# A change to a kernel

A Trainium2 kernel in raw Bass. Each change is traced through the code before it is run; then its result is given, and at the end why.

## The inputs

From the reference program:

~~~python
kernel_name = 'mk_seq_preln_d2_jaxref_r8_10c911'
~~~

The reference program's inputs, by name, type and shape:

~~~text
L0_attn_x: float32 [16, 512, 128]
L0_attn_Wq: float32 [128, 128]
L0_attn_Wk: float32 [128, 128]
L0_attn_Wv: float32 [128, 128]
L0_ffn_w_gate: int32 [384, 128]
L0_ffn_w_up: int32 [384, 128]
L0_ffn_w_down: int32 [128, 384]
L1_attn_mask: int32 [2, 256]
L1_attn_Wq: float32 [128, 128]
L1_attn_Wk: float32 [128, 128]
L1_attn_Wv: float32 [128, 128]
L1_attn_gq: float32 [8]
L1_attn_bq: float32 [8]
L1_attn_gk: float32 [8]
L1_attn_bk: float32 [8]
L1_attn_Wo: float32 [128, 128]
L1_attn_bo: float32 [128]
L1_ffn_norm_w: float32 [128]
L1_ffn_router_w: float32 [128, 8]
L1_ffn_w1: float32 [8, 128, 256]
L1_ffn_w3: float32 [8, 128, 256]
L1_ffn_w2: float32 [8, 256, 128]
~~~

## The kernel

This version passes the check below. Parts that the changes do not touch are left out, as marked.

~~~python
from contextlib import ExitStack
import concourse.bass as bass
from concourse import mybir
F32 = mybir.dt.float32
BF16 = mybir.dt.bfloat16
I32 = mybir.dt.int32
U32 = mybir.dt.uint32
ALU = mybir.AluOpType
ACT = mybir.ActivationFunctionType
X_AXIS = mybir.AxisListType.X
P = 128
BATCHES, SEQ, DIM = 16, 512, 128
TILES = SEQ // P
HEADS, HD = 16, 8
QUADS = HEADS // 4
STEPS = BATCHES * QUADS
SLOT = 64
MCOL = 48
HIDDEN = 384
EXPERTS, FF, LOOPS = 8, 256, 2
NEG = -1e30
RSQRT_SEED = float(0x5F3759DF)
def at_least(eng, sem, count, most=None):
    if isinstance(count, int):
        if most is not None:
            count = min(count, most)
        if count <= 0:
            return
    eng.wait_ge(sem, count)
def within(v, end):
    return not isinstance(v, int) or 0 <= v < end
class Chain:
    def __init__(self, eng, sem, start):
        self.eng, self.sem, self.start, self.n = eng, sem, start, 0
    def link(self, ins):
        self.n += 1
        ins.then_inc(self.sem, 1)
        self.eng.wait_ge(self.sem, self.start + self.n)
RSQRT_LINKS = 9
def rsqrt_seed(c, y, v):
    c.link(c.eng.tensor_scalar(y.bitcast(I32), v.bitcast(I32), -0.5, RSQRT_SEED, ALU.mult, ALU.add))
def newton(c, y, v, t):
    e = c.eng
    c.link(e.tensor_tensor(t, y, y, ALU.mult))
    c.link(e.scalar_tensor_tensor(t, v, -0.5, t, ALU.mult, ALU.mult))
    return e.scalar_tensor_tensor(y, t, 1.5, y, ALU.add, ALU.mult)
def rsqrt(c, y, v, t):
    rsqrt_seed(c, y, v)
    for k in range(2):
        c.link(newton(c, y, v, t))
    return newton(c, y, v, t)
MOMENT_LINKS = 4
LN_LINKS = MOMENT_LINKS + 1 + RSQRT_LINKS + 1
def tile_of(t, i):
    return t[:, bass.ds(i, 1), :].rearrange("p a d -> p (a d)")
class Norm:
    def __init__(self, sb):
        self.stats = sb("stats", [P, TILES, 6], F32)
        self.mean = sb("mean", [P, TILES], F32)
        self.diff = sb("diff", [P, TILES], F32)
        self.m2 = sb("m2", [P, TILES], F32)
# ... lines 62 to 72 stand in the diff
        c.link(e.tensor_tensor(self.diff[:, :], even, odd, ALU.subtract))
        e.tensor_scalar(self.mean[:, :], self.mean[:, :], 0.5, None, ALU.mult)
# ... lines 75 to 89 stand in the diff
        rawi = ctx.enter_context(nc.sbuf_tensor("rawi", [P, len(ints), P], I32))
        rawf = ctx.enter_context(nc.sbuf_tensor("rawf", [P, len(ints), P], F32))
        ps = ctx.enter_context(nc.psum_tensor("ps_setup", [P, 2, 512], F32))
        def sem(name):
            return ctx.enter_context(nc.semaphore(name))
        x_in, w_in, small_in, const, scaled, turned, taken = (
            sem(s) for s in ("x_in", "w_in", "small_in", "const", "scaled", "turned", "taken"))
        n_mats = len(mats) + len(ints)
        dests = [d for d, _ in mats] + [d for d, _ in ints]
        block = ctx.enter_context(nc.Block())
        @block.sync
        def _(sp):
            for k, (_, src) in enumerate(mats):
                sp.dma_start(raw[:, k, :], src).then_inc(w_in, 16)
            for k, (_, src) in enumerate(ints):
                sp.dma_start(rawi[:, k, :], src).then_inc(w_in, 16)
# ... lines 106 to 109 left out
        def _(act):
            for dst, src in w["small"]:
                act.dma_start(dst, src).then_inc(small_in, 16)
            act.wait_ge(small_in, 16 * len(w["small"]))
        @block.gpsimd
        def _(pool):
            for m in (w["ident"], w["identb"], w["mask_qk"], w["mask_kq"]):
                last = pool.memset(m[:, :], 0.0)
            last.then_inc(const, 1)
            pool.wait_ge(const, 1)
            for m in (w["ident"], w["identb"]):
                last = pool.affine_select(out=m[:, :], in_=m[:, :], compare_op=ALU.not_equal, fill=1.0, base=0,
                                          pattern=[[-1, P]], channel_multiplier=1)
            last.then_inc(const, 1)
# ... lines 124 to 133 left out
        def _(pe):
            pe.wait_ge(const, 2)
            pe.wait_ge(w_in, 16 * n_mats)
            for k in range(n_mats):
# ... lines 138 to 141 left out
                src = raw[:, k, :] if k < len(mats) else rawf[:, k - len(mats), :]
                pe.transpose(ps[:, k % 2, 0:P], src, w["ident"][:, :]).then_inc(turned, 1)
        @block.vector
        def _(dve):
            dve.wait_ge(w_in, 16 * n_mats)
            dve.tensor_scalar(rawf[:, :, :], rawi[:, :, :], 1.0 / 127.0, None, ALU.mult).then_inc(scaled, 1)
            for k, dst in enumerate(dests):
                dve.wait_ge(turned, k + 1)
                dve.tensor_copy(dst, ps[:, k % 2, 0:P]).then_inc(taken, 1)
            dve.wait_ge(taken, n_mats)
def attention(nc, tag, x, w, causal):
    scale = 1.0 if causal else float(DIM) ** -0.5
    with ExitStack() as ctx:
# ... lines 155 to 158 left out
        ps = ctx.enter_context(nc.psum_tensor(tag + "ps", [P, 8, 512], F32))
        S1, S2, T, O, OX, A = (0, 1), (2, 3), 4, 5, 6, 7
        psT = ps[:, T, :].bitcast(BF16).rearrange("p (a t) -> p a t", a=2)
        psOX = ps[:, OX, :].rearrange("p (t j c) -> p t j c", t=TILES, j=4)
        psA = ps[:, A, :]
        norm = Norm(sb)
        xn = sb("xn", [P, TILES, DIM], F32)
        xnT = sb("xnT", [P, SEQ], F32)
        qk = sb("qk", [P, 2, SEQ], F32)
        rest = sb("rest", [P, 2, SEQ], F32)
        parts = sb("parts", [P, 2, 2, TILES, HEADS, SLOT], BF16)
        vv = sb("vv", [P, 2, TILES, HEADS, 32], F32)
        KT = sb("KT", [P, 4, 2, SEQ], BF16)
        Q1 = sb("Q1", [P, 2, 4, SEQ], BF16)
        Q2 = sb("Q2", [P, 2, 4, SEQ], BF16)
# ... lines 174 to 179 left out
        ao = sb("ao", [P, 2, TILES, DIM], F32)
        if causal:
            gsum = sb("gsum", [P, 2 * TILES * HEADS], F32)
            gvar = sb("gvar", [P, 2 * TILES * HEADS], F32)
            grs = sb("grs", [P, 2 * TILES * HEADS], F32)
            gtmp = sb("gtmp", [P, 2 * TILES * HEADS], F32)
# ... lines 186 to 189 left out
        xn_ready = sem("xn_ready")
        a_made = sem("a_made")
        a_used = sem("a_used")
        h_cast, m_cast, parts_ready = sem("h_cast"), sem("m_cast"), sem("parts_ready")
        rest_m, rest_l = sem("rest_m"), sem("rest_l")
        t1_made, t1_used = sem("t1_made"), sem("t1_used")
        t2_made, t2_used = sem("t2_made"), sem("t2_used")
        s1_made, s1_used = sem("s1_made"), sem("s1_used")
        s2_made, exp_done = sem("s2_made"), sem("exp_done")
# ... lines 199 to 201 left out
        ln_chain, fin_chain, m_chain = sem("ln_chain"), sem("fin_chain"), sem("m_chain")
        if causal:
            head_chain, pool_chain = sem("head_chain"), sem("pool_chain")
            mean_ready, centred, squared, rstd_ready, qk_ready = (
                sem(s) for s in ("mean_ready", "centred", "squared", "rstd_ready", "qk_ready"))
            g_made, g_used = sem("g_made"), sem("g_used")
        FILLS = 4
        HEAD_LINKS = 3 + RSQRT_LINKS
        POOL_LINKS = 2
        ALL_FILLS = FILLS * BATCHES
        def run(eng, step):
            for n in range(-6, 8):
                step(n // 8, n % 8)
            with eng.Fori(1, STEPS // 8 - 1) as g:
                for r in range(8):
                    step(g, r)
            for n in range(STEPS - 8, STEPS + 5):
                step(n // 8, n % 8)
        def width(i):
            return P * (i + 1) if causal else SEQ
        def first(i):
            return P * i if causal else 0
        block = ctx.enter_context(nc.Block())
        @block.tensor
        def _(pe):
            pe.wait_ge(zeroed, 2)
            def step(g, r):
                n, b, qd = 8 * g + r, 2 * g + r // 4, r % 4
                def s1(u):
                    j, i = u // 4, u % 4
                    if u % 8 == 0:
                        at_least(pe, t1_used, 2 * n + 1 + u // 8)
                    at_least(pe, s1_used, 16 * n + u - 1)
                    mm = pe.matmul(ps[:, S1[u % 2], 0:width(i)], Q1[:, r % 2, j, i * P:(i + 1) * P],
                                   KT[:, r % 4, j // 2, 0:width(i)], start=True, stop=not causal)
                    if causal:
# ... lines 238 to 240 left out
                def s2(u):
                    j, i = u // 4, u % 4
                    if u == 0:
                        at_least(pe, t2_used, n - 1)
                    at_least(pe, exp_done, 16 * (n - 2) + u - 1)
                    mm = pe.matmul(ps[:, S2[u % 2], first(i):SEQ], KT[:, (r - 2) % 4, j // 2, i * P:(i + 1) * P],
                                   Q2[:, r % 2, j, first(i):SEQ], start=True, stop=not causal)
                    if causal:
                        mm = pe.matmul(ps[:, S2[u % 2], i * P:(i + 1) * P], w["identb"][:, :],
                                       w["mask_kq"][:, :], start=False, stop=True)
                    mm.then_inc(s2_made, 1)
                def av(k):
                    kt, j = k // 4, k % 4
                    if k == 0:
                        at_least(pe, exp_done, 16 * (n - 2))
                        at_least(pe, ot_ready, n - 3)
                        if (r - 3) % 4 == 0:
                            at_least(pe, a_used, FILLS * (2 * g + (r - 3) // 4 + 1))
# ... lines 259 to 264 left out
                def t1(pair, k):
                    if k == 0:
                        at_least(pe, t1_used, 2 * (n + 1) + pair)
                        at_least(pe, t2_used, n - 1 + pair, STEPS)
                        if pair == 0 and (r + 1) % 4 == 0:
                            at_least(pe, parts_ready, 2 * (2 * g + (r + 1) // 4 + 1))
                    par, q0 = ((r + 1) // 4) % 2, 4 * ((r + 1) % 4) + 2 * pair
                    which = 1 - k // 2
# ... lines 273 to 279 stand in the diff
                        at_least(pe, m_ready, n)
                        at_least(pe, t1_used, 2 * (n + 1) + 1, 2 * STEPS)
                        at_least(pe, t2_used, n - 1)
                    par, q0 = ((r - 1) // 4) % 2, 4 * ((r - 1) % 4) + 2 * (k // 2)
# ... lines 284 to 290 stand in the diff
                    at_least(pe, fin_chain, 2 * (n - 4))
                    for t in range(TILES):
                        mm = pe.transpose(ps[:, OX, t * P:(t + 1) * P], OT[:, r % 2, t * P:(t + 1) * P],
                                          w["ident"][:, :])
                    mm.then_inc(ox_made, 1)
                def bank_a(batch, k, src, weights):
                    at_least(pe, a_used, FILLS * batch + k)
                    if causal and k == 3:
                        at_least(pe, g_used, 2 * (b - 1), 2 * BATCHES)
                    for t in range(TILES):
                        if weights is None:
                            mm = pe.transpose(psA[:, t * P:(t + 1) * P], src[:, t, :], w["ident"][:, :])
                        else:
                            mm = pe.matmul(psA[:, t * P:(t + 1) * P], src[:, t * P:(t + 1) * P], weights[:, :],
                                           start=True, stop=True)
                    mm.then_inc(a_made, 1)
                for u in range(16):
                    if within(n, STEPS):
                        s1(u)
                    if within(n - 2, STEPS):
                        s2(u)
# ... lines 312 to 323 stand in the diff
                        if u == 0:
                            at_least(pe, fin_chain, 8 * (b - 1))
                            at_least(pe, a_used, FILLS * (b + 1) + 3, ALL_FILLS)
                            for t in range(TILES):
                                mm = pe.transpose(psA[:, t * P:(t + 1) * P], ao[:, (r // 4) % 2, t, :],
                                                  w["ident"][:, :])
                            mm.then_inc(g_made, 1)
                        if u == 4:
# ... lines 332 to 336 left out
                    if qd == 3 and within(b + 1, BATCHES) and u == 1:
                        bank_a(b + 1, 3, xnT, w["wv"])
                    if qd == 3 and within(b + 2, BATCHES):
                        if u == 5:
                            at_least(pe, xn_ready, b + 3)
                            bank_a(b + 2, 0, xn, None)
                        if u == 9:
                            bank_a(b + 2, 1, xnT, w["wq"])
                        if u == 12:
                            bank_a(b + 2, 2, xnT, w["wk"])
            run(pe, step)
        @block.scalar
        def _(act):
            act.wait_ge(zeroed, 2)
# ... lines 351 to 363 stand in the diff
                    at_least(act, av_done, n - 3)
                    at_least(act, ox_made, n - 5)
                    act.activation(OT[:, r % 2, :], ps[:, O, :], ACT.Copy).then_inc(ot_ready, 1)
                for u in range(16):
                    if within(n - 2, STEPS):
                        j, i = u // 4, u % 4
                        if u == 0:
                            at_least(act, av_done, n - 3)
# ... lines 372 to 400 stand in the diff
                            act.activation(vv[:, 1 - par, :, :, 0:HD].rearrange("p t h e -> p (t h) e"),
                                           psA.rearrange("p (g e) -> p g e", e=HD), ACT.Copy).then_inc(a_used, 1)
                    if qd == 3 and within(b + 2, BATCHES):
                        for k, u0, dst in ((0, 6, xnT[:, :]), (1, 10, qk[:, 0, :]), (2, 13, qk[:, 1, :])):
                            if u == u0:
                                at_least(act, a_made, FILLS * (b + 2) + k + 1)
                                act.activation(dst, psA, ACT.Copy).then_inc(a_used, 1)
            run(act, step)
        @block.vector
        def _(dve):
            dve.memset(Q1[:, :, :, :].rearrange("p a j t -> p (a j t)").bitcast(U32), 0)
            dve.memset(Q2[:, :, :, :].rearrange("p a j t -> p (a j t)").bitcast(U32), 0)
            dve.memset(vv[:, :, :, :, :], 0.0).then_inc(vv_zeroed, 1)
            dve.wait_ge(vv_zeroed, 1)
            dve.memset(vv[:, :, :, :, HD], 1.0).then_inc(zeroed, 1)
            dve.wait_ge(zeroed, 2)
# ... lines 417 to 427 stand in the diff
                        if u == 0:
                            at_least(dve, m_ready, n - 1)
# ... lines 430 to 444 stand in the diff
                        c.link(dve.reciprocal(rec[:, :, :], psOX[:, :, :, HD]))
# ... lines 446 to 495 stand in the diff
            pool.memset(parts[:, :, :, :, :, :].rearrange("p a q t h c -> p (a q t h c)").bitcast(U32), 0)\
                .then_inc(parts_zeroed, 1)
            pool.memset(nought[:, :, :], 0.0)
            pool.wait_ge(parts_zeroed, 1)
            for a in range(2):
                ones = parts[:, a, 1, :, :, MCOL:MCOL + 3].rearrange("p t h c -> p (t h) c")
                last = pool.memset(ones, 1.0)
            last.then_inc(zeroed, 1)
            pool.wait_ge(zeroed, 2)
            def step(g, r):
                n, b, qd = 8 * g + r, 2 * g + r // 4, r % 4
                par = (r // 4) % 2
                now = parts[:, 1 - par, :, :, :, :].rearrange("p a t h (s e) -> p a (t h) s e", e=HD)
                groups = qk[:, :, :].rearrange("p a (g e) -> p (a g) e", e=HD)
                c = Chain(pool, pool_chain, POOL_LINKS * (b + 1)) if causal else None
                def each_head(t):
                    return t[:, :].unsqueeze(2).to_broadcast([P, 2 * TILES * HEADS, HD])
                def each_group(t, a):
                    return t[:, a, :].unsqueeze(1).to_broadcast([P, TILES * HEADS, HD])
                def halves(t, a):
                    return t[:, a, :].rearrange("p (g e) -> p g e", e=HD)
                if causal and within(b + 1, BATCHES):
# ... lines 518 to 527 stand in the diff
                        for a in range(2):
                            last = pool.tensor_tensor(halves(qk, a), halves(qk, a), each_group(w["offset"], a), ALU.add)
                        last.then_inc(qk_ready, 1)
                if qd == 2 and within(b + 1, BATCHES):
                    at_least(pool, h_cast, 3 * (b + 2))
                    for a in range(2):
                        last = pool.tensor_tensor(halves(rest, a), halves(qk, a), now[:, a, :, 0, :], ALU.subtract)
                    last.then_inc(rest_m, 1)
                    at_least(pool, m_cast, 2 * (b + 2))
                    for a, place in ((0, 3), (1, 1)):
                        last = pool.tensor_tensor(halves(rest, a), halves(rest, a), now[:, a, :, place, :], ALU.subtract)
                    last.then_inc(rest_l, 1)
                if within(n, STEPS):
                    c = Chain(pool, m_chain, 4 * n)
                    cols = parts[:, par, 0, :, 4 * qd:4 * qd + 4, :]
                    value = nmax[:, r % 2, :, :]
                    at_least(pool, s1_used, 16 * (n + 1))
                    for k in range(3):
                        part = pool.tensor_tensor(cols[:, :, :, MCOL + k], value, nought[:, :, :], ALU.add)
                        if k == 2:
                            part.then_inc(m_ready, 1)
                            break
                        c.link(part)
# ... lines 551 to 553 left out
def swiglu_int(nc, x, w):
    CH = HIDDEN // P
    with ExitStack() as ctx:
# ... lines 557 to 560 left out
        ps = ctx.enter_context(nc.psum_tensor("ffn_ps", [P, 8, 512], F32))
        T, G, U, D = 0, (1, 2), (3, 4), (5, 6)
        norm = Norm(sb)
        xn = sb("xn", [P, TILES, DIM], F32)
# ... lines 565 to 567 left out
        xn_ready, t_made, t_used = sem("xn_ready"), sem("t_made"), sem("t_used")
        g_made, sg_ready, h_ready = sem("g_made"), sem("sg_ready"), sem("h_ready")
        d_made, x_added, ln_chain = sem("d_made"), sem("x_added"), sem("ln_chain")
        def run(eng, step):
            for b in range(-2, 2):
                step(b // 2, b % 2)
            with eng.Fori(1, BATCHES // 2 - 1) as g:
                for r in range(2):
                    step(g, r)
            for b in range(BATCHES - 2, BATCHES + 1):
# ... lines 578 to 580 left out
        def _(pe):
            def step(g, r):
                b = 2 * g + r
                for c in range(CH):
                    if within(b, BATCHES):
# ... lines 586 to 592 left out
                    if c == 0 and within(b - 1, BATCHES):
# ... lines 594 to 600 left out
                    if c == 1 and within(b + 1, BATCHES):
                        at_least(pe, xn_ready, b + 2)
                        at_least(pe, t_used, b + 1)
                        for t in range(TILES):
                            mm = pe.transpose(ps[:, T, t * P:(t + 1) * P], xn[:, t, :], w["ident"][:, :])
# ... lines 606 to 608 left out
        def _(act):
            def step(g, r):
                b = 2 * g + r
                for c in range(CH):
                    if within(b, BATCHES):
# ... lines 614 to 617 left out
                    if c == 1 and within(b + 1, BATCHES):
                        at_least(act, t_made, b + 2)
                        at_least(act, g_made, CH * b)
                        act.activation(xnT[:, 1 - r, :], ps[:, T, :], ACT.Copy).then_inc(t_used, 1)
            run(act, step)
        @block.vector
        def _(dve):
            def step(g, r):
                b = 2 * g + r
                if within(b + 1, BATCHES):
                    c = Chain(dve, ln_chain, LN_LINKS * (b + 1))
                    at_least(dve, t_made, b + 1)
                    norm.layernorm(c, lambda i: xn[:, i, :], x, b + 1).then_inc(xn_ready, 1)
                for c in range(CH):
                    if within(b, BATCHES):
# ... lines 633 to 636 left out
                        dve.tensor_tensor(hT[:, r, c, :], ps[:, U[k], :], sg[:, k, :], ALU.mult).then_inc(h_ready, 1)
                    if c == 1 and within(b - 1, BATCHES):
                        at_least(dve, d_made, b)
                        xs = x[:, bass.ds(4 * (b - 1), TILES), :]
                        dve.tensor_tensor(xs, xs, ps[:, D[1 - r], :].rearrange("p (t d) -> p t d", d=DIM), ALU.add)\
                           .then_inc(x_added, 1)
            run(dve, step)
def experts(nc, x, z, w, tri, ins, out):
    HB = BATCHES // 2
    HT = HB * TILES
    CAP = (HT + 1) * P
    SLOT_TILES = 2 * HT + EXPERTS
    ITERS = HB // 2
    IT = HT // ITERS
    TPI = SLOT_TILES // ITERS
    UNITS = 2 * LOOPS
    RING = 6
    LAG = 3
    assert TPI % RING == 0 and TPI % 2 == 0
    with ExitStack() as ctx:
# ... lines 657 to 662 left out
        ps = ctx.enter_context(nc.psum_tensor("moe_ps", [P, 8, 512], F32))
        GU, X, H, Y, T, R = (0, 1), 2, 3, 4, 5, 7
        psT = ps[:, T:T + 2, :].rearrange("p a n -> p (a n)")
# ... lines 666 to 682 left out
        mean, diff, m2, var, rstd, tmp, ms = (
            sb(name, [P, IT], F32) for name in ("mean", "diff", "m2", "var", "rstd", "rtmp", "ms"))
        yg = sb("yg", [P, 2, IT, DIM], F32)
        zn = sb("zn", [P, IT, DIM], F32)
        xn = sb("xn", [P, IT, DIM], F32)
        xnT = sb("xnT", [P, IT * P], F32)
        lg, sh, sh2, pr, key, at = (
            sb(name, [P, IT, EXPERTS], F32) for name in ("lg", "sh", "sh2", "pr", "key", "at"))
        mx, tot, both, best = (sb(name, [P, IT], F32) for name in ("mx", "tot", "both", "best"))
# ... lines 692 to 712 left out
        pair = sb("pair", [P, EXPERTS, EXPERTS], F32)
# ... lines 714 to 733 left out
        gat_ready, xn_ready, t_made, t_used = sem("gat_ready"), sem("xn_ready"), sem("t_made"), sem("t_used")
# ... lines 735 to 739 left out
        def run(ph, eng, step):
            step(0)
            with eng.Fori(1, ITERS - 1) as j:
# ... lines 743 to 774 left out
        def _(pe):
            pe.wait_ge(const, 3)
            pe.wait_ge(w_in, 16 * (2 + EXPERTS))
            for ph in range(-1, UNITS + 1):
                expert = {}
                def load(j, i):
                    unit, at = (ph, TPI * j + i - 1) if ph < UNITS else (ph - 1, SLOT_TILES + i - 1)
                    return pe.value_load(expert_of[0:1, unit % 2, bass.ds(LAG + at, 1)],
# ... lines 783 to 814 left out
                def step(j):
                    for i in range(TPI):
                        if 0 <= ph < UNITS:
                            tile(j, i)
                        for stage in stages(ph, j, i) if ph + 1 < UNITS else []:
                            q = ITERS * (ph + 1) + j
                            if stage == 10:
                                at_least(pe, xn_ready, q + 1)
                                at_least(pe, t_used, 2 * q)
                                for t in range(IT):
                                    mm = pe.transpose(psT[:, t * P:(t + 1) * P], xn[:, t, :], w["ident"][:, :])
# ... lines 826 to 834 left out
                            if stage == 14:
                                at_least(pe, sel_ready, q + 1)
                                pe.matmul(psK, upper[:, :], selb[:, :, :], start=True, stop=False)
                                for t in range(IT):
                                    mm = pe.matmul(psK[:, t + 1:, :], ones[:, :],
                                                   selb[:, t, :].unsqueeze(1).to_broadcast([P, IT - t, EXPERTS]),
# ... lines 841 to 848 left out
        def _(act):
            for ph in range(-1, UNITS + 1):
                def tile(j, i):
                    n, end = SLOT_TILES * ph + TPI * j + i, SLOT_TILES * UNITS
                    if within(n, end):
                        at_least(act, x_turned, n + 1)
                        at_least(act, gu_made, n - 1)
                        act.activation(xinT[:, i % 2, :], ps[:, X, 0:P], ACT.Copy, scale=w["norm_w"][:, 0:1])\
# ... lines 857 to 861 left out
                    if within(n - 2, end):
                        at_least(act, h_turned, n - 1)
                        at_least(act, y_made, n - 4)
                        act.activation(hT[:, i % 2, :], ps[:, H, 0:FF], ACT.Copy).then_inc(h_copied, 1)
# ... lines 866 to 875 left out
                def step(j):
                    for i in range(TPI):
                        if 0 <= ph < UNITS:
                            tile(j, i)
                        for stage in stages(ph, j, i) if ph + 1 < UNITS else []:
                            q = ITERS * (ph + 1) + j
                            if stage == 10:
                                at_least(act, r_made, q)
                                for a in range(2):
                                    at_least(act, t_made, 2 * q + a + 1)
                                    act.activation(xnT[:, 4 * P * a:4 * P * (a + 1)], ps[:, T + a, :], ACT.Copy,
# ... lines 887 to 909 left out
        def _(pool):
# ... lines 911 to 919 left out
            for ph in range(-1, UNITS + 1):
# ... lines 921 to 926 left out
                def gather(j):
# ... lines 928 to 930 left out
                    pool.tensor_tensor(spare[:, 0:1], nought[:, 0:1], nought[:, 0:1], ALU.add).then_inc(gather_go, 1)
# ... lines 932 to 936 left out
                def scatter(j):
# ... lines 938 to 940 left out
                    pool.tensor_tensor(spare[:, 1:2], nought[:, 0:1], nought[:, 0:1], ALU.add).then_inc(scatter_go, 1)
                    for k in range(2):
                        for t in range(IT):
                            pool.indirect_dma_start(rows_in[(ph + 1) % 2],
                                                    bass.IndirectOffsetOnAxis(ap=scat_idx[:, k, t:t + 1], axis=0),
                                                    xn[:, t, :], None).then_inc(scattered, 16)
# ... lines 947 to 955 left out
        def _(dve):
# ... lines 957 to 964 left out
            def side_links(ph):
                if ph + 1 >= UNITS:
                    return 2
                return (2 if ph >= 1 else LN_LINKS + 1) + MOMENT_LINKS + 2 + RSQRT_LINKS + 1 + 20
            for ph in range(-1, UNITS + 1):
                half = (ph + 1) % 2
                links_before = ITERS * sum(side_links(k) for k in range(-1, ph))
                def tile(j, i):
                    n, end = SLOT_TILES * ph + TPI * j + i, SLOT_TILES * UNITS
                    if within(n - 1, end):
# ... lines 975 to 977 left out
                        dve.tensor_tensor(h[:, k, :], ps[:, GU[k], FF:2 * FF], sg[:, k, :], ALU.mult).then_inc(h_ready, 1)
# ... lines 979 to 987 left out
                def gather_index(j):
                    dve.tensor_scalar(gval[:, :, :], keep_w[:, half, :, tiles_at(j)], 1.0, None, ALU.mult)
                    dve.tensor_copy(gat_idx[:, :, :], keep_at[:, half, :, tiles_at(j)]).then_inc(gat_ready, 1)
                    at_least(dve, gat_ready, ITERS * (ph - 1) + j + 1)
                def add_rows(c, j, k, t0):
                    for t in range(t0, t0 + IT // 2):
                        old = tile_of(z, HT * half + IT * j + t) if k == 0 else zn[:, t, :]
                        last = dve.scalar_tensor_tensor(zn[:, t, :], yg[:, k, t, :], gval[:, k, t:t + 1], old,
                                                        ALU.mult, ALU.add)
                    return last
                def bn(src):
                    for t in range(IT):
                        last = dve.bn_stats(stats[:, t, :], src(t))
                    return last
                def moments(c):
                    even, odd = stats[:, :, 1], stats[:, :, 4]
                    dve.tensor_tensor(mean[:, :], even, odd, ALU.add)
                    dve.tensor_tensor(m2[:, :], stats[:, :, 2], stats[:, :, 5], ALU.add)
                    c.link(dve.tensor_tensor(diff[:, :], even, odd, ALU.subtract))
                    dve.tensor_scalar(mean[:, :], mean[:, :], 0.5, None, ALU.mult)
                    dve.tensor_scalar(m2[:, :], m2[:, :], 1.0 / DIM, None, ALU.mult)
                    c.link(dve.scalar_tensor_tensor(diff[:, :], diff[:, :], 0.25, diff[:, :], ALU.mult, ALU.mult))
                    c.link(dve.tensor_tensor(var[:, :], m2[:, :], diff[:, :], ALU.add))
                def over(t):
                    return t[:, :].unsqueeze(2).to_broadcast([P, IT, EXPERTS])
                def each_tile(t, n=IT):
                    return t.unsqueeze(1).to_broadcast([P, n, EXPERTS])
                def choose(c, k, scores, top):
                    c.link(dve.tensor_tensor(key[:, :, :], scores, over(top), ALU.is_equal))
                    c.link(dve.tensor_tensor(key[:, :, :], key[:, :, :], each_tile(falling[:, :]), ALU.mult))
                    c.link(dve.tensor_reduce(best[:, :], key[:, :, :], X_AXIS, ALU.max))
                    c.link(dve.tensor_tensor(sel[:, k, :, :], key[:, :, :], over(best), ALU.is_equal))
                def side(c, j, stage):
                    q = ITERS * (ph + 1) + j
                    gathers, routes = ph >= 1, ph + 1 < UNITS
                    if gathers:
# ... lines 1024 to 1034 left out
                        if stage == 4 and not routes:
                            xs = x[:, bass.ds(HT * half + IT * j, IT), :]
                            dve.tensor_tensor(xs, xs, zn[:, :, :], ALU.add).then_inc(x_done, 1)
                            at_least(dve, x_done, ITERS * (ph - UNITS + 1) + j + 1)
                    else:
# ... lines 1040 to 1050 left out
                        if stage == 4:
                            for t in range(IT):
                                last = dve.tensor_scalar(zn[:, t, :], tile_of(x, HT * half + IT * j + t),
# ... lines 1054 to 1070 left out
                    if stage == 9:
                        at_least(dve, scattered, 16 * 2 * IT * q)
                        for t in range(IT):
                            last = dve.tensor_scalar(xn[:, t, :], zn[:, t, :], rstd[:, t:t + 1], None, ALU.mult)
                        last.then_inc(xn_ready, 1)
# ... lines 1076 to 1080 left out
                    if stage == 12:
# ... lines 1082 to 1085 left out
                        dve.tensor_reduce(second[:, :], sh2[:, :, :], X_AXIS, ALU.max).then_inc(second_ready, 1)
# ... lines 1087 to 1108 left out
                    if stage == 16:
# ... lines 1110 to 1113 left out
                        dve.tensor_copy(keep_at[:, half, :, tiles_at(j)], atw[:, :, :]).then_inc(scat_ready, 1)
                        at_least(dve, scat_ready, q + 1)
                def make_tables(u):
                    par = u % 2
# ... lines 1118 to 1152 left out
                    dve.tensor_tensor(where, where, moved_by[:, :], ALU.add).then_inc(tables, 1)
# ... lines 1154 to 1231 left out
~~~

## The check

Each version is built for the chip and then run in the instruction-level simulator with its race detector on. The run must end, and the outputs must be finite and agree with the reference within bounds. A version can fail by a data race, a semaphore race, a deadlock, NaN or inf, wrong values, a read of memory that it has not written, or a refusal by the build. The simulator fills memory that was never written with NaN and refuses most reads of bytes that still belong to an earlier tile.

## Change 1, to the kernel above

~~~diff
--- before.py
+++ after.py
@@ -62,11 +62,12 @@
         self.var = sb("var", [P, TILES], F32)
         self.rstd = sb("rstd", [P, TILES], F32)
         self.tmp = sb("rtmp", [P, TILES], F32)
-    def moments(self, c, src):
-        e = c.eng
+    def stats_of(self, e, src):
         for i in range(TILES):
             last = e.bn_stats(self.stats[:, i, :], src(i))
-        c.link(last)
+        return last
+    def from_stats(self, c):
+        e = c.eng
         even, odd = self.stats[:, :, 1], self.stats[:, :, 4]
         e.tensor_tensor(self.mean[:, :], even, odd, ALU.add)
         e.tensor_tensor(self.m2[:, :], self.stats[:, :, 2], self.stats[:, :, 5], ALU.add)
@@ -75,15 +76,17 @@
         e.tensor_scalar(self.m2[:, :], self.m2[:, :], 1.0 / DIM, None, ALU.mult)
         c.link(e.scalar_tensor_tensor(self.diff[:, :], self.diff[:, :], 0.25, self.diff[:, :], ALU.mult, ALU.mult))
         c.link(e.tensor_tensor(self.var[:, :], self.m2[:, :], self.diff[:, :], ALU.add))
-    def layernorm(self, c, dst, x, b):
-        e = c.eng
-        self.moments(c, lambda i: tile_of(x, 4 * b + i))
-        c.link(e.tensor_scalar(self.var[:, :], self.var[:, :], 1e-5, None, ALU.add))
-        c.link(rsqrt(c, self.rstd[:, :], self.var[:, :], self.tmp[:, :]))
+    def apply(self, e, dst, x, b):
         for i in range(TILES):
             last = e.tensor_scalar(dst(i), tile_of(x, 4 * b + i),
                                    self.mean[:, i:i + 1], self.rstd[:, i:i + 1], ALU.subtract, ALU.mult)
         return last
+    def layernorm(self, c, dst, x, b):
+        c.link(self.stats_of(c.eng, lambda i: tile_of(x, 4 * b + i)))
+        self.from_stats(c)
+        c.link(c.eng.tensor_scalar(self.var[:, :], self.var[:, :], 1e-5, None, ALU.add))
+        c.link(rsqrt(c, self.rstd[:, :], self.var[:, :], self.tmp[:, :]))
+        return self.apply(c.eng, dst, x, b)
 def setup(nc, sems, x_dram, x, w, mats, ints, tri):
     with ExitStack() as ctx:
         raw = ctx.enter_context(nc.sbuf_tensor("raw", [P, len(mats), P], F32))
@@ -273,7 +276,7 @@
                     for t in (2 * (k % 2), 2 * (k % 2) + 1):
                         hs = parts[:, par, which, t, q0:q0 + 2, :].rearrange("p h c -> p (h c)")
                         mm = pe.transpose(psT[:, which, t * P:(t + 1) * P], hs, w["identb"][:, :])
-                    if k == 3:
+                    if k % 2 == 1:
                         mm.then_inc(t1_made, 1)
                 def t2(k):
                     if k == 0:
@@ -284,7 +287,7 @@
                     for t in (2 * (k % 2), 2 * (k % 2) + 1):
                         hs = parts[:, par, 0, t, q0:q0 + 2, :].rearrange("p h c -> p (h c)")
                         mm = pe.transpose(psT[:, k // 2, t * P:(t + 1) * P], hs, w["identb"][:, :])
-                    if k == 3:
+                    if k % 2 == 1:
                         mm.then_inc(t2_made, 1)
                 def ox():
                     at_least(pe, ot_ready, n - 3)
@@ -312,12 +315,15 @@
                     if within(n - 3, STEPS):
                         for k in {0: (), 1: (), 2: (0, 1), 3: (2, 3)}.get(u, (u,)):
                             av(k)
-                    if within(n + 1, STEPS) and u < 4:
-                        t1(0, u)
-                    if within(n + 1, STEPS) and 11 <= u < 15:
-                        t1(1, u - 11)
-                    if within(n - 1, STEPS) and 5 <= u < 9:
-                        t2(u - 5)
+                    for k in {1: (0, 1), 2: (2, 3)}.get(u, ()):
+                        if within(n + 1, STEPS):
+                            t1(0, k)
+                    for k in {5: (0, 1), 6: (2, 3)}.get(u, ()):
+                        if within(n - 1, STEPS):
+                            t2(k)
+                    for k in {10: (0, 1), 11: (2, 3)}.get(u, ()):
+                        if within(n + 1, STEPS):
+                            t1(1, k)
                     if within(n - 4, STEPS) and u == 4:
                         ox()
                     if causal and qd == 0 and within(b - 2, BATCHES):
@@ -351,13 +357,13 @@
             def step(g, r):
                 n, b, qd = 8 * g + r, 2 * g + r // 4, r % 4
                 par = (r // 4) % 2
-                def cast_k(batch, part, sem_):
+                def cast_k(part, sem_, piece):
                     kp = parts[:, 1 - par, 1, :, :, :].rearrange("p t h (s e) -> p (t h) s e", e=HD)
                     src = (qk if part == 0 else rest)[:, 1, :].rearrange("p (g e) -> p g e", e=HD)
-                    if part < 2:
+                    if part < 2 and piece == 0:
                         act.activation(kp[:, :, part:part + 4:3, :], src.unsqueeze(2).to_broadcast([P, 64, 2, HD]),
                                        ACT.Copy).then_inc(sem_, 1)
-                    if part != 1:
+                    if part != 1 and piece == 1:
                         at = 5 if part == 0 else 2
                         act.activation(kp[:, :, at, :], src, ACT.Copy).then_inc(sem_, 1)
                 if within(n - 4, STEPS):
@@ -372,29 +378,32 @@
                         at_least(act, s2_made, 16 * (n - 2) + u + 1)
                         act.activation(PT[:, r % 2, i, j, first(i):SEQ], ps[:, S2[u % 2], first(i):SEQ], ACT.Exp,
                                        scale=scale).then_inc(exp_done, 1)
-                    if within(n - 1, STEPS) and u == 8:
-                        at_least(act, t2_made, n)
-                        for j in range(4):
-                            half = slice(64 * (j % 2), 64 * (j % 2) + 64)
-                            last = act.activation(Q2[half, (r - 1) % 2, j, :], psT[half, j // 2, :], ACT.Copy)
-                        last.then_inc(t2_used, 1)
+                    if within(n - 1, STEPS) and 6 <= u < 10:
+                        j = u - 6
+                        half = slice(64 * (j % 2), 64 * (j % 2) + 64)
+                        at_least(act, t2_made, 2 * (n - 1) + j // 2 + 1)
+                        last = act.activation(Q2[half, (r - 1) % 2, j, :], psT[half, j // 2, :], ACT.Copy)
+                        if j == 3:
+                            last.then_inc(t2_used, 1)
                     if causal and qd == 0:
                         if within(b - 2, BATCHES) and u == 1:
                             at_least(act, g_made, 2 * (b - 2) + 1)
                             act.activation(aoT[:, :], psA, ACT.Copy).then_inc(g_used, 1)
-                        if within(b + 1, BATCHES) and u == 6:
+                        if within(b + 1, BATCHES) and u in (11, 12):
                             at_least(act, centred, b + 2)
-                            act.activation(rest[:, :, :], qk[:, :, :], ACT.Square).then_inc(squared, 1)
+                            act.activation(rest[:, u - 11, :], qk[:, u - 11, :], ACT.Square).then_inc(squared, 1)
                     if within(b + 1, BATCHES):
                         if qd == 1 and u == 12:
                             at_least(act, qk_ready if causal else a_used, (b + 2) if causal else FILLS * (b + 1) + 3)
-                            cast_k(b + 1, 0, h_cast)
+                            cast_k(0, h_cast, 0)
+                        if qd == 1 and u == 13:
+                            cast_k(0, h_cast, 1)
                         if qd == 2 and u == 5:
                             at_least(act, rest_m, b + 2)
-                            cast_k(b + 1, 1, m_cast)
+                            cast_k(1, m_cast, 0)
                         if qd == 2 and u == 12:
                             at_least(act, rest_l, b + 2)
-                            cast_k(b + 1, 2, parts_ready)
+                            cast_k(2, parts_ready, 1)
                         if qd == 3 and u == 2:
                             at_least(act, a_made, FILLS * (b + 1) + 4)
                             at_least(act, av_done, n - 3)
@@ -417,11 +426,16 @@
             def step(g, r):
                 n, b, qd = 8 * g + r, 2 * g + r // 4, r % 4
                 par = (r // 4) % 2
-                def cast_q(part):
+                def cast_q(part, piece):
                     qp = parts[:, 1 - par, 0, :, :, :].rearrange("p t h (s e) -> p (t h) s e", e=HD)
                     src = (qk if part == 0 else rest)[:, 0, :].rearrange("p (g e) -> p g e", e=HD)
                     at, k = ((0, 3), (3, 2), (5, 1))[part]
-                    return dve.tensor_copy(qp[:, :, at:at + k, :], src.unsqueeze(2).to_broadcast([P, 64, k, HD]))
+                    g = slice(32 * piece, 32 * piece + 32)
+                    return dve.tensor_copy(qp[:, g, at:at + k, :], src[:, g, :].unsqueeze(2).to_broadcast([P, 32, k, HD]))
+                if causal and qd == 0 and within(b + 1, BATCHES):
+                    head = Chain(dve, head_chain, HEAD_LINKS * (b + 1))
+                if qd == 2 and within(b + 2, BATCHES):
+                    ln = Chain(dve, ln_chain, LN_LINKS * (b + 2))
                 for u in range(16):
                     if within(n, STEPS):
                         j, i = u // 4, u % 4
@@ -430,15 +444,18 @@
                         at_least(dve, s1_made, 16 * n + u + 1)
                         dve.tensor_reduce(nmax[:, r % 2, i, j:j + 1], ps[:, S1[u % 2], 0:width(i)], X_AXIS, ALU.max,
                                           negate=True).then_inc(s1_used, 1)
-                    if within(n + 1, STEPS) and u in (3, 14):
-                        pair = u // 14
-                        at_least(dve, t1_made, 2 * (n + 1) + pair + 1)
-                        if pair == 0:
-                            at_least(dve, s2_made, 16 * (n - 2))
+                    if within(n + 1, STEPS) and u in (2, 3, 4, 11, 12, 13):
+                        pair, piece = u // 11, (u - 2) % 9
                         slot = (r + 1) % 2
-                        dve.tensor_copy(KT[:, (r + 1) % 4, pair, :], psT[:, 1, :])
-                        dve.tensor_copy(Q1[0:64, slot, 2 * pair, :], psT[0:64, 0, :])
-                        dve.tensor_copy(Q1[64:P, slot, 2 * pair + 1, :], psT[64:P, 0, :]).then_inc(t1_used, 1)
+                        at_least(dve, t1_made, 4 * (n + 1) + 2 * pair + (2 if piece else 1))
+                        if piece == 0:
+                            if pair == 0:
+                                at_least(dve, s2_made, 16 * (n - 2))
+                            dve.tensor_copy(KT[:, (r + 1) % 4, pair, :], psT[:, 1, :])
+                        if piece == 1:
+                            dve.tensor_copy(Q1[0:64, slot, 2 * pair, :], psT[0:64, 0, :])
+                        if piece == 2:
+                            dve.tensor_copy(Q1[64:P, slot, 2 * pair + 1, :], psT[64:P, 0, :]).then_inc(t1_used, 1)
                     if within(n - 4, STEPS) and u == 6:
                         c = Chain(dve, fin_chain, 2 * (n - 4))
                         at_least(dve, ox_made, n - 3)
@@ -446,50 +463,79 @@
                         dst = ao[:, 1 - par, :, 32 * qd:32 * qd + 32].rearrange("p t (j e) -> p t j e", e=HD)
                         c.link(dve.tensor_tensor(dst, psOX[:, :, :, 0:HD],
                                                  rec[:, :, :].unsqueeze(3).to_broadcast([P, TILES, 4, HD]), ALU.mult))
+                    if within(n - 4, STEPS) and u == 8 and not causal:
                         xs = x[:, bass.ds(4 * (b - 1), TILES), 32 * qd:32 * qd + 32]
-                        if not causal:
-                            dve.tensor_tensor(xs, xs, ao[:, 1 - par, :, 32 * qd:32 * qd + 32], ALU.add)
+                        dve.tensor_tensor(xs, xs, ao[:, 1 - par, :, 32 * qd:32 * qd + 32], ALU.add)
                     if causal and qd == 0:
                         if within(b - 2, BATCHES) and u == 5:
                             at_least(dve, g_made, 2 * (b - 2) + 2)
                             dve.tensor_tensor(proj[:, :, :], psA.rearrange("p (t d) -> p t d", d=DIM),
                                               w["bo"][:, :].unsqueeze(1).to_broadcast([P, TILES, DIM]), ALU.add)\
                                .then_inc(g_used, 1)
+                        if within(b - 2, BATCHES) and u == 7:
                             at_least(dve, g_used, 2 * (b - 2) + 2)
                             xs = x[:, bass.ds(4 * (b - 2), TILES), :]
                             dve.tensor_tensor(xs, xs, proj[:, :, :], ALU.add)
                     if causal and qd == 0 and within(b + 1, BATCHES):
-                        c = Chain(dve, head_chain, HEAD_LINKS * (b + 1))
+                        def sums(dst, src, a):
+                            return dve.tensor_reduce(dst[:, 64 * a:64 * a + 64],
+                                                     src[:, a, :].rearrange("p (g e) -> p g e", e=HD), X_AXIS, ALU.add)
                         if u == 0:
                             at_least(dve, a_used, FILLS * (b + 1) + 3)
-                            c.link(dve.tensor_reduce(gsum[:, :], qk[:, :, :].rearrange("p a (g e) -> p (a g) e", e=HD),
-                                                     X_AXIS, ALU.add))
+                            sums(gsum, qk, 0)
+                        if u == 1:
+                            head.link(sums(gsum, qk, 1))
                             dve.tensor_scalar(gsum[:, :], gsum[:, :], 1.0 / HD, None, ALU.mult).then_inc(mean_ready, 1)
-                        if u == 9:
-                            c.n = 1
-                            at_least(dve, squared, b + 2)
-                            c.link(dve.tensor_reduce(gvar[:, :], rest[:, :, :].rearrange("p a (g e) -> p (a g) e", e=HD),
-                                                     X_AXIS, ALU.add))
-                            c.link(dve.tensor_scalar(gvar[:, :], gvar[:, :], 1.0 / HD, 1e-5, ALU.mult, ALU.add))
-                            rsqrt(c, grs[:, :], gvar[:, :], gtmp[:, :]).then_inc(rstd_ready, 1)
-                            assert c.n == HEAD_LINKS
+                        if u == 12:
+                            at_least(dve, squared, 2 * (b + 1) + 1)
+                            sums(gvar, rest, 0)
+                        if u == 13:
+                            at_least(dve, squared, 2 * (b + 1) + 2)
+                            head.link(sums(gvar, rest, 1))
+                        if u == 14:
+                            head.link(dve.tensor_scalar(gvar[:, :], gvar[:, :], 1.0 / HD, 1e-5, ALU.mult, ALU.add))
+                            rsqrt_seed(head, grs[:, :], gvar[:, :])
+                    if causal and qd == 1 and within(b + 1, BATCHES):
+                        if u == 0:
+                            head = Chain(dve, head_chain, HEAD_LINKS * (b + 1))
+                            head.n = 4
+                        if u in (0, 1):
+                            head.link(newton(head, grs[:, :], gvar[:, :], gtmp[:, :]))
+                        if u == 2:
+                            newton(head, grs[:, :], gvar[:, :], gtmp[:, :]).then_inc(rstd_ready, 1)
+                            assert head.n == HEAD_LINKS
                     if within(b + 1, BATCHES):
-                        if qd == 1 and u == 12:
+                        if qd == 1 and u == 14:
                             at_least(dve, qk_ready if causal else a_used, (b + 2) if causal else FILLS * (b + 1) + 3)
-                            at_least(dve, t2_made, 4 * b)
+                            at_least(dve, t2_made, 8 * b)
                             dve.memset(parts[:, 1 - par, 0, :, :, MCOL:MCOL + 3].rearrange("p t h c -> p (t h) c"), 0.0)
-                            cast_q(0).then_inc(h_cast, 1)
+                            cast_q(0, 0)
+                        if qd == 1 and u == 15:
+                            cast_q(0, 1).then_inc(h_cast, 1)
                         if qd == 2 and u == 5:
                             at_least(dve, rest_m, b + 2)
-                            cast_q(1).then_inc(m_cast, 1)
-                        if qd == 2 and u == 12:
+                            cast_q(1, 0)
+                        if qd == 2 and u == 6:
+                            cast_q(1, 1).then_inc(m_cast, 1)
+                        if qd == 2 and u == 14:
                             at_least(dve, rest_l, b + 2)
-                            cast_q(2).then_inc(parts_ready, 1)
-                    if qd == 2 and u == 8 and within(b + 2, BATCHES):
-                        c = Chain(dve, ln_chain, LN_LINKS * (b + 2))
-                        at_least(dve, a_made, FILLS * (b + 1) + 1)
-                        norm.layernorm(c, lambda i: xn[:, i, :], x, b + 2).then_inc(xn_ready, 1)
-                        assert c.n == LN_LINKS
+                            cast_q(2, 0)
+                        if qd == 2 and u == 15:
+                            cast_q(2, 1).then_inc(parts_ready, 1)
+                    if qd == 2 and within(b + 2, BATCHES):
+                        if u == 0:
+                            at_least(dve, a_made, FILLS * (b + 1) + 1)
+                            ln.link(norm.stats_of(dve, lambda i: tile_of(x, 4 * (b + 2) + i)))
+                        if u == 1:
+                            norm.from_stats(ln)
+                            ln.link(dve.tensor_scalar(norm.var[:, :], norm.var[:, :], 1e-5, None, ALU.add))
+                            rsqrt_seed(ln, norm.rstd[:, :], norm.var[:, :])
+                        if u in (7, 9):
+                            ln.link(newton(ln, norm.rstd[:, :], norm.var[:, :], norm.tmp[:, :]))
+                        if u == 10:
+                            ln.link(newton(ln, norm.rstd[:, :], norm.var[:, :], norm.tmp[:, :]))
+                            norm.apply(dve, lambda i: xn[:, i, :], x, b + 2).then_inc(xn_ready, 1)
+                            assert ln.n == LN_LINKS
             run(dve, step)
         @block.gpsimd
         def _(pool):
@@ -518,10 +564,9 @@
                     if qd == 0:
                         at_least(pool, mean_ready, b + 2)
                         pool.tensor_tensor(groups, groups, each_head(gsum), ALU.subtract).then_inc(centred, 1)
+                    if qd == 1:
                         at_least(pool, rstd_ready, b + 2)
                         c.link(pool.tensor_tensor(groups, groups, each_head(grs), ALU.mult))
-                    if qd == 1:
-                        c.n = 1
                         for a in range(2):
                             last = pool.tensor_tensor(halves(qk, a), halves(qk, a), each_group(w["gain"], a), ALU.mult)
                         c.link(last)
~~~

### Trace

1. The hunks in order.
- `Norm`: `moments` and `layernorm` become `stats_of`, `from_stats` and `apply`, plus a rebuilt `layernorm`; buffers are `stats` to `tmp`.
- `t1` and `t2`: `t1_made` and `t2_made` now rise at `k % 2 == 1`, twice per call group; bank T=4.
- PE schedule: t1(0) at u=1,2; t2 at u=5,6; t1(1) at u=10,11.
- ACT: `cast_k` gets `piece`; the Q2 copies spread over u=6..9; Square is split over u=11,12; h_cast pieces fall at u=12,13.
- DVE: `cast_q` is halved; `head` and `ln` chains are carried over several u; KT/Q1 copies are split over u=2,3,4 and 11,12,13; the residual adds move to u=8 and u=7; `gsum` and `gvar` sums are halved; newton steps spread; the LN is spread over qd=2.
- Pool: the `rstd_ready` wait and the `grs` multiply move to qd=1.

2. Do the chain counts still meet their asserts? LN: `stats_of` 1, `from_stats` 3 (4), +1e-5 (5), seed (6), then three newtons at u=7, 9, 10, each two inner links and one outer: 9, 12, 15. LN_LINKS = 4+1+9+1 = 15. `swiglu_int`'s `layernorm` gives 15 as well. Head: u=1 gives 1, u=13 gives 2, u=14 gives 3 and the seed 4; qd=1 restarts at `head.n = 4`, then 7, 10, and two inner links make 12. HEAD_LINKS = 3+9 = 12. Pool: a new `Chain` has n=0, one link for `grs` and one for gain makes 2 = POOL_LINKS, both within the qd=1 step.

3. Do the other semaphore thresholds follow? `squared` rises twice per batch: for b=-1 the DVE waits 1 and 2. `h_cast` gets ACT 2 plus DVE 1 = 3, against `3 * (b + 2)`. `m_cast` gets 1+1, `parts_ready` 1+1. `cast_k` places: piece 0 of part 0 writes 0 and 3, piece 1 writes 5; part 1 writes 1 and 4; part 2 writes 2. All six places are filled. `cast_q` covers groups 0..31 and 32..63; its local `g` hides only the loop value, which it does not use.

4. `t2_made` is now 2 per step. The DVE waits `8 * b` before the memset of `parts[:, 1 - par, 0, ...]`: batch b-1 ends at step 4b-1, so 8b increments cover its last transpose. `t1_made` for step m, pair p is 4m+2p+1 after k=1 and +2 after k=3; the DVE's `4 * (n + 1) + 2 * pair + (2 if piece else 1)` matches for n=-1 (1, 2, 3, 4) and a middle n=8 (37, 38, 39, 40).

5. Can the new placement deadlock? PE u=10 needs `t2_used` n; ACT raises it at u=9 after exp(9), and exp(9) needs only s2(9), already issued. PE u=5 needs `t1_used` 2(n+1)+1, raised by the DVE at u=4, and `m_ready` n from Pool's step n-1. Pool in qd=1 waits `rstd_ready` from DVE u=2, and the DVE waits `qk_ready` only at u=14. Pool in qd=2 waits `m_cast`, given at u=6. `parts_ready`, given at qd=2 u=15, is wanted by PE at qd=3 u=1. No cycle shows.

6. Are reused SBUF bytes ordered? KT[(r+1)%4] last fed s2 of step n-3; piece 0 waits `s2_made` 16(n-2), which covers it. Q1's slot last fed s1 of step n-1, covered by the DVE's own `s1_made` waits. Q2[(r-1)%2] last fed s2 of n-3, finished before ACT's `s2_made` 16(n-2)+7 at u=6. `rest` squares wait `centred`, which follows `mean_ready`, issued by the DVE after its last cast from `rest`. ACT's overwrite of `qk` at qd=3 hangs on PE's `xn_ready` wait; the DVE raises that at qd=2 u=10, after its `rest_m` wait at u=5, so Pool's read is closed. `grs` is rewritten at qd=0 u=14, after the previous `qk_ready` was awaited.

7. PSUM bank 4. `psT` is `ps[:, T, :]` seen as bf16 [P, 2, 512]; both halves, 1024 bytes each, are one 2 KiB bank. `which = 1 - k // 2` sends k=0,1 to half 1 and k=2,3 to half 0. What separates DVE's reading of half 1 from PE's writing of half 0?
PE, step n: u=1 runs `t1(0, 0)` and `t1(0, 1)`, and the last raises `t1_made` to 4(n+1)+1. At u=2 it runs s1(2), s2(2), av, then `t1(0, 2)` and `t1(0, 3)`. Inside `t1` the only waits sit under `if k == 0`, so k=2 waits for no reader.
DVE, u=2: after reducing s1(2) it waits 4(n+1)+1 and runs `dve.tensor_copy(KT[:, (r + 1) % 4, pair, :], psT[:, 1, :])`, all 128 partitions of bank 4.

8. Does another wait order them by accident? PE at u=2 waits `s1_used` 16n+1, the reduction of s1(0), long before that copy. Its s2 waits concern ACT's exp, and av(0) concerns `exp_done` and `ot_ready`. The DVE copy needs s1(2) done and the k=1 signal; PE's next work after s1(2) and s2(2) leads to k=2. Neither side waits for the other. Before the change the single signal at k=3 closed this; now the early signal opens it. The first occurrence is n=-1: s1 and s2 are absent, PE runs k=0..3 almost back to back, and the DVE is released after k=1.
The Trainium skill's PSUM page says that a TensorE write and a VectorE read on the same bank and quadrant collide even at disjoint columns, with wrong data read, and tells the author to guard by bank, not address.

9. The same in pair 1: PE u=11 writes k=2,3 while DVE u=11 reads half 1 on 4(n+1)+3. In t2, ACT at u=6 waits `2 * (n - 1) + 1` and copies `psT[half, 0, :]`, while PE at u=6 writes `psT[:, 1, ...]` for k=2,3. In the t2 case the quadrants also overlap, since the transposes write all 128 partitions. The DVE's and ACT's full-bank use against each other stays apart through `t1_used` and `t2_used`.

10. Operands: the split copies have at most [P, 32, k, 8], bf16 out on DVE, legal. The halved sums read `src[:, a, :]` as 64 groups of 8 and write 64 columns each.

11. Weighing: counts, chains and SBUF reuse hold, the values would be right by address, and no cycle appears. What remains is the unordered PE write beside a DVE or ACT read in bank 4, present at every step from n=-1. The byte ranges are disjoint, so the forecast depends on the detector working by bank, which the check's mention of bank conflicts suggests. The expected first failure is a race on PSUM bank 4 between `t1(0, 2)` and the KT copy.

Verdict before the run: it fails with a data race (chance of passing: 24 in 100).

### Result

The version failed with a data race.

~~~text
PsumBankConflict: PSUM bank conflict (core 0): DVE READ(l0_ps) and the earlier PE WRITE(l0_ps) both use PSUM bank 4, partitions 0-31, and nothing orders them: the earlier instruction is PE instruction #40 and engine DVE is only synchronized with PE instructions through #32.
Prior Instruction I-230 :  PE Matmult out=[dt.bfloat16@l0_ps_set+4480:[[8192, 128], [1, 128]]] in=[dt.bfloat16@identb_set:[[128, 128], [1, 128]], dt.bfloat16@l0_parts_set+3072:[[16384, 128], [1, 128]]] start_tensor_calc=True stop_tensor_calc=True is_transpose=True tile_size=(128, 128) tile_position=(0, 0)  update:S[l0_t1_made]++1
Current Instruction I-5333 : DVE TensorCopy wait:S[l0_t1_made]>=1 out=[dt.bfloat16@l0_KT_set:[[4096, 128], [1, 512]]] in=[dt.bfloat16@l0_ps_set+4608:[[8192, 128], [1, 512]]] 
~~~

## Trying a fix

Steps 7 to 9 found it. Offset 4480 is half 0, t=3, so PE #40 ends `t1(0, 3)`; count 1 orders the DVE read at 4608 only through #32. Both readers must await the group's second signal, the Q2 copies in ACT included.

~~~diff
--- before.py
+++ after.py
@@ -382,5 +382,5 @@
                         j = u - 6
                         half = slice(64 * (j % 2), 64 * (j % 2) + 64)
-                        at_least(act, t2_made, 2 * (n - 1) + j // 2 + 1)
+                        at_least(act, t2_made, 2 * n)
                         last = act.activation(Q2[half, (r - 1) % 2, j, :], psT[half, j // 2, :], ACT.Copy)
                         if j == 3:
@@ -448,5 +448,5 @@
                         pair, piece = u // 11, (u - 2) % 9
                         slot = (r + 1) % 2
-                        at_least(dve, t1_made, 4 * (n + 1) + 2 * pair + (2 if piece else 1))
+                        at_least(dve, t1_made, 4 * (n + 1) + 2 * pair + 2)
                         if piece == 0:
                             if pair == 0:
~~~

Every read of bank 4 now follows all transposes of its group, and the next group already waits for `t1_used` or `t2_used`. The second signals come at PE u=2, 6 and 11, which need only earlier reductions, exponentials and copies, so the later waits close no cycle. Both increments of a group come from PE in order, and `8 * b` still fits. The risk is a fault elsewhere in the moved chains or left-out lines, hidden by this early stop. Chance of passing: 86 in 100.

The patched version passed the check.

The patch cures the fault: the patched version passed, though not run on a chip. It gives up the early release of half 1 in `t1` and of half 0 in `t2`, and no reader now uses a group's first signal on its own. The ACT edit was not tested alone. "need only earlier reductions, exponentials and copies" is false: `t2(0)` also waits `m_ready`, and `t1(0, 0)` waits `parts_ready` when `(r + 1) % 4 == 0`. At `qd == 3` waits also stand between the two signals of a group: `a_used` at u=1, with `g_used` if causal, and `xn_ready` and `a_used` at u=5. The patched run ended, so none of these waits closed a cycle.

## Why change 1 failed

The deciding rule is that accesses to PSUM by two different engines must be ordered by bank and quadrant, not by address. It is in the message and on the PSUM page of the Trainium skill, which reports `PSUM_COLLISION` and wrong data, so a chip would be harmed if the two overlap in time. Before the change the single increment at `k == 3` protected both readers: no copy began until the group's last transpose, and `t1_used` and `t2_used` held back the next group.

The trace in hindsight. The forecast was right. Step 7 decided it, with the exact pair of group and copy, and step 8 showed that no other wait orders them and gave n=-1, which the wait for 1 in I-5333 gives, since 4(n+1)+1 is 1 only there; the source offset of I-230 agrees.

Step 11 is false in "present at every step from n=-1". With STEPS = 64 the steps run to 68, but `t1` ends at n=62 and `t2` at n=64. Step 11 also cites "the check's mention of bank conflicts", but the check as printed names none. The result settles that doubt: between two engines in PSUM, the detector works by bank and quadrant.

The ACT and `t2` race of step 9 follows from the code, but no message names it; the patched version closes it with the wait for `2 * n`. The counts in steps 2 to 4 recompute correctly.

Step 8 lists the waits of av(0) as `exp_done` and `ot_ready`, but when `(r - 3) % 4 == 0` it also waits `a_used`, and lines 259 to 264 of `av` are not printed. At n=-1 `av` does not run, so the race found does not rest on them.

Step 8 is false in "PE runs k=0..3 almost back to back". At n=-1 `qd` is 3, so `bank_a(b + 1, 3, xnT, w["wv"])` runs at the end of u=1, between k=1 and k=2. Its wait for `a_used` concerns ACT's earlier fills, not the KT copy, so the race stands.

To carry over. When one completion signal for a PSUM tile is split into earlier partial ones, check whether the producer's remaining writes fall in the same bank and quadrants as the part released; disjoint columns do not separate a TensorE write from a VectorE or ScalarE read.
